# Layer-0 aggregation: sharing the one-hot encoding between ScalarE and VectorE, with an iota copy in spare PSUM columns and block addresses loaded one group ahead

A Trainium2 kernel in raw Bass, reviewed for correctness before it was run.

## The reference

~~~python
import numpy as np
import jax
import jax.numpy as jnp
def _softmax(x, axis=-1):
    return jax.nn.softmax(x, axis=axis)
def _gelu(x):
    return jax.nn.gelu(x, approximate=True)
def _silu(x):
    return jax.nn.silu(x)
def _sigmoid(x):
    return jax.nn.sigmoid(x)
def _layernorm(x, axis=-1, eps=1e-05):
    m = jnp.mean(x, axis=axis, keepdims=True)
    v = jnp.var(x, axis=axis, keepdims=True)
    return (x - m) / jnp.sqrt(v + eps)
def _scatter_add(tgt, idx, src, axis=0):
    return tgt.at[idx].add(src)
def _segment_sum(src, seg, n):
    return jax.ops.segment_sum(src, seg, n)
kernel_name = 'mk_gnn_resnorm_d2_gnn_r8_3cdf98'
def setup_inputs(seed: int=0):
    np.random.seed(seed)
    _w = jnp.asarray
    def _rec_inputs():
        import jax
        import jax.numpy as jnp
        _gk = jax.random.key(seed)
        x = -0.0003713 + 1 * jax.random.normal(jax.random.fold_in(_gk, 1), (12500, 256), jnp.float32)
        src = jax.random.randint(jax.random.fold_in(_gk, 2), (200000,), 0, 12500, jnp.int32)
        dst = jax.random.randint(jax.random.fold_in(_gk, 3), (200000,), 0, 12500, jnp.int32)
        _o = jnp.argsort(dst, stable=True)
        src = src[_o]
        dst = dst[_o]
        edge_type_64 = jax.random.randint(jax.random.fold_in(_gk, 12), (200000,), 0, 64, jnp.int32)
        return (x, src, dst, edge_type_64)
    x, src, dst, edge_type_64 = _rec_inputs()
    def _L0_gnn_setup():
        import jax, jax.numpy as jnp
        import numpy as np
        N_NODES = 6250
        N_EDGES = 62500
        IN_DIM = 256
        HID = 64
        HEADS = 4
        N_REL = 64
        key = jax.random.key(seed)
        ks = jax.random.split(key, 16)
        s = 0.02
        return {'node_features': jax.random.normal(ks[0], (N_NODES, IN_DIM), jnp.float32), 'edge_index': jax.random.randint(ks[1], (2, N_EDGES), 0, N_NODES, jnp.int32), 'edge_relations': jax.random.randint(ks[2], (N_EDGES,), 0, N_REL, jnp.int32), 'query_emb': jax.random.normal(ks[3], (IN_DIM,), jnp.float32), 'Wq': jax.random.normal(ks[4], (IN_DIM, HID * HEADS), jnp.float32) * s, 'bq': jnp.zeros((HID * HEADS,), jnp.float32), 'Wk': jax.random.normal(ks[5], (IN_DIM, HID * HEADS), jnp.float32) * s, 'bk': jnp.zeros((HID * HEADS,), jnp.float32), 'Wv': jax.random.normal(ks[6], (IN_DIM, HID * HEADS), jnp.float32) * s, 'bv': jnp.zeros((HID * HEADS,), jnp.float32), 'rel_w': jax.random.normal(ks[7], (N_REL, HID), jnp.float32) * s, 'Wo': jax.random.normal(ks[8], (HID * HEADS, IN_DIM), jnp.float32) * s, 'bo': jnp.zeros((IN_DIM,), jnp.float32), 'gamma': jnp.ones((IN_DIM,), jnp.float32), 'beta': jnp.zeros((IN_DIM,), jnp.float32)}
    _L0_gnn_all = _L0_gnn_setup()
    _L0_gnn_in = {k: v for k, v in _L0_gnn_all.items() if k in ('query_emb', 'Wq', 'bq', 'Wk', 'bk', 'Wv', 'bv', 'rel_w', 'Wo', 'bo', 'gamma', 'beta')}
    del _L0_gnn_all
    def _L1_gnn_setup():
        import jax, jax.numpy as jnp
        import numpy as np
        N = 1250
        E = 40000
        D = 256
        key = jax.random.key(seed)
        ks = jax.random.split(key, 10)
        s = 1.0 / np.sqrt(D)
        return {'x0': jax.random.normal(ks[0], (N, D), jnp.float32), 'edge_index': jax.random.randint(ks[1], (2, E), 0, N, jnp.int32), 'W1': jax.random.normal(ks[2], (D, D), jnp.float32) * s, 'b1': jax.random.normal(ks[3], (D,), jnp.float32) * s, 'W2': jax.random.normal(ks[4], (D, D), jnp.float32) * s, 'b2': jax.random.normal(ks[5], (D,), jnp.float32) * s, 'wa1': jax.random.normal(ks[6], (D,), jnp.float32) * s, 'ba1': jax.random.normal(ks[7], (1,), jnp.float32) * s, 'wa2': jax.random.normal(ks[8], (D,), jnp.float32) * s, 'ba2': jax.random.normal(ks[9], (1,), jnp.float32) * s}
    _L1_gnn_all = _L1_gnn_setup()
    _L1_gnn_in = {k: v for k, v in _L1_gnn_all.items() if k in ('W1', 'b1', 'W2', 'b2', 'wa1', 'ba1', 'wa2', 'ba2')}
    del _L1_gnn_all
    return {'x': x, 'src': src, 'dst': dst, 'edge_type_64': edge_type_64, 'L0_gnn_query_emb': _L0_gnn_in['query_emb'], 'L0_gnn_Wq': _L0_gnn_in['Wq'], 'L0_gnn_bq': _L0_gnn_in['bq'], 'L0_gnn_Wk': _L0_gnn_in['Wk'], 'L0_gnn_bk': _L0_gnn_in['bk'], 'L0_gnn_Wv': _L0_gnn_in['Wv'], 'L0_gnn_bv': _L0_gnn_in['bv'], 'L0_gnn_rel_w': _L0_gnn_in['rel_w'], 'L0_gnn_Wo': _L0_gnn_in['Wo'], 'L0_gnn_bo': _L0_gnn_in['bo'], 'L0_gnn_gamma': _L0_gnn_in['gamma'], 'L0_gnn_beta': _L0_gnn_in['beta'], 'L1_gnn_W1': _L1_gnn_in['W1'], 'L1_gnn_b1': _L1_gnn_in['b1'], 'L1_gnn_W2': _L1_gnn_in['W2'], 'L1_gnn_b2': _L1_gnn_in['b2'], 'L1_gnn_wa1': _L1_gnn_in['wa1'], 'L1_gnn_ba1': _L1_gnn_in['ba1'], 'L1_gnn_wa2': _L1_gnn_in['wa2'], 'L1_gnn_ba2': _L1_gnn_in['ba2']}
def reference(x, src, dst, edge_type_64, L0_gnn_query_emb, L0_gnn_Wq, L0_gnn_bq, L0_gnn_Wk, L0_gnn_bk, L0_gnn_Wv, L0_gnn_bv, L0_gnn_rel_w, L0_gnn_Wo, L0_gnn_bo, L0_gnn_gamma, L0_gnn_beta, L1_gnn_W1, L1_gnn_b1, L1_gnn_W2, L1_gnn_b2, L1_gnn_wa1, L1_gnn_ba1, L1_gnn_wa2, L1_gnn_ba2):
    import jax
    import jax.numpy as jnp
    def _L0_gnn_ref(node_features, edge_index, edge_relations, query_emb, Wq, bq, Wk, bk, Wv, bv, rel_w, Wo, bo, gamma, beta):
        import jax, jax.numpy as jnp
        import numpy as np
        N_NODES = 6250
        N_EDGES = 62500
        IN_DIM = 256
        HID = 64
        HEADS = 4
        N_REL = 64
        N = node_features.shape[0]
        D = rel_w.shape[1]
        H = Wq.shape[1] // D
        enh = node_features + 0.1 * query_emb[None, :]
        Q = (enh @ Wq + bq).reshape(N, H, D)
        K = (enh @ Wk + bk).reshape(N, H, D)
        V = (enh @ Wv + bv).reshape(N, H, D)
        src, dst = (edge_index[0], edge_index[1])
        rel = rel_w[edge_relations]
        mod_k = K[src] + 0.2 * rel[:, None, :]
        scores = jnp.einsum('ehd,ehd->eh', Q[dst], mod_k) / D ** 0.5
        seg_max = jax.ops.segment_max(scores, dst, num_segments=N)
        ex = jnp.exp(scores - seg_max[dst])
        denom = jax.ops.segment_sum(ex, dst, num_segments=N)
        w = ex / denom[dst]
        agg = jax.ops.segment_sum(w[:, :, None] * V[src], dst, num_segments=N)
        deg = jax.ops.segment_sum(jnp.ones((src.shape[0],), jnp.float32), dst, num_segments=N)
        msgs = jnp.where(deg[:, None, None] > 0, agg, V)
        out = msgs.reshape(N, H * D) @ Wo + bo
        x = out + node_features
        mu = jnp.mean(x, axis=-1, keepdims=True)
        var = jnp.var(x, axis=-1, keepdims=True)
        return (x - mu) / jnp.sqrt(var + 1e-05) * gamma + beta
    def _L1_gnn_ref(x0, edge_index, W1, b1, W2, b2, wa1, ba1, wa2, ba2):
        import jax, jax.numpy as jnp
        import numpy as np
        N = 1250
        E = 40000
        D = 256
        n = x0.shape[0]
        leaky = lambda v: jax.nn.leaky_relu(v, 0.2)
        x0_i = leaky(x0 @ W1 + b1)
        x0_j = leaky(x0 @ W2 + b2)
        a1 = x0_i @ wa1 + ba1[0]
        a2 = x0_j @ wa2 + ba2[0]
        row, col = (edge_index[0], edge_index[1])
        att = jax.nn.sigmoid(a1[row] + a2[col])
        msg = att[:, None] * x0_j[col]
        out = jax.ops.segment_sum(msg, row, num_segments=n)
        return out + x0
    edge_index = jnp.stack([src, dst])
    x = _layernorm(x + _L0_gnn_ref(x, edge_index, edge_type_64, L0_gnn_query_emb, L0_gnn_Wq, L0_gnn_bq, L0_gnn_Wk, L0_gnn_bk, L0_gnn_Wv, L0_gnn_bv, L0_gnn_rel_w, L0_gnn_Wo, L0_gnn_bo, L0_gnn_gamma, L0_gnn_beta), axis=-1)
    x = _layernorm(x + _L1_gnn_ref(x, edge_index, L1_gnn_W1, L1_gnn_b1, L1_gnn_W2, L1_gnn_b2, L1_gnn_wa1, L1_gnn_ba1, L1_gnn_wa2, L1_gnn_ba2), axis=-1)
    return x
_drawn_inputs = setup_inputs
def setup_inputs(seed=0):
    import zlib
    import numpy as np
    out = dict(_drawn_inputs(seed))
    spreads = {'L0_gnn_bq': (0.0, 0.8),
     'L0_gnn_bk': (0.0, 2.0),
     'L0_gnn_bv': (0.0, 0.1),
     'L0_gnn_bo': (0.0, 0.1),
     'L0_gnn_gamma': (1.0, 0.2),
     'L0_gnn_beta': (0.0, 0.1)}
    factors = {'L0_gnn_query_emb': 5.262,
     'L0_gnn_Wq': 8.0,
     'L0_gnn_Wk': 8.0,
     'L0_gnn_Wv': 2.92,
     'L0_gnn_rel_w': 64.0,
     'L1_gnn_b1': 8.0}
    for name, (base, spread) in spreads.items():
        noise = np.random.default_rng([zlib.crc32(name.encode()), seed]).standard_normal(out[name].shape)
        drawn = base * np.exp(spread * noise) if base else spread * noise
        out[name] = jnp.asarray(drawn.astype(out[name].dtype))
    for name, factor in factors.items():
        out[name] = (out[name] * factor).astype(out[name].dtype)
    return out
~~~

## The kernel before

This version passed the check below.

Parts that the change does not touch are left out, as marked.

~~~python
import concourse.bass as bass
from concourse import mybir
from contextlib import ExitStack
fp32 = mybir.dt.float32
bf16 = mybir.dt.bfloat16
i32 = mybir.dt.int32
ALU = mybir.AluOpType
ACT = mybir.ActivationFunctionType
AX = mybir.AxisListType
P = 128
N = 12500
E = 200000
D = 256
H = 4
DH = D // H
R = 64
NB = -(-N // P)
LAST_ROWS = N - (NB - 1) * P
T = -(-E // P)
U = 4
V = 4
TURN = U * V
LAG = 2
RING = 32
LANDING = RING // U
TG = -(-T // U)
LEAD = 5
ATT_RING = 8
KV_RING = 5
SPREAD = 3
X_RING = 6
DEEP = 10
G = -(-(T + NB - 1) // TURN) * V
QUARTER = G // 4
S = G * U
BANKS = -(-S // 512)
C = S // P
AW = D + H
XW = D + 4
LOGN = 18
FREE = 11
F = (1 << LOGN) // P
NODE_BITS = 14
NODE_MASK = (1 << NODE_BITS) - 1
KEY_BIAS = 1 << 30
PAD_NODE = NB * P - 1
EPS = 1e-5
LOWEST = -1.0e30
# ... lines 49 to 59 left out
MERGES, MERGED_AT, MERGED_IN = plan_merges()
# ... lines 61 to 86 left out
def early(b, n=2):
    return isinstance(b, int) and b < n
def skewed(eng, stages, step=None):
    deepest = max(lag for lag, _ in stages)
    first = -(-(deepest + 4) // 4) * 4
# ... lines 92 to 107 left out
def rows_of(b):
    return LAST_ROWS if isinstance(b, int) and b == NB - 1 else P
def blocks_of(nc, eng, places, g):
    at = (g % QUARTER) * U
    return nc.values_load_multi_w_load_instructions(
# ... lines 113 to 119 left out
def gnn_kernel(nc, x, src, dst, edge_type, query, wq, bq, wk, bk, wv, bv, rel_w, wo, bo, gamma, beta,
               w1, b1, w2, b2, wa1, ba1, wa2, ba2, out):
    with ExitStack() as ctx:
        def sb(name, shape, dt=fp32):
            return ctx.enter_context(nc.sbuf_tensor(name, shape, dt))
        def dram(name, shape, dt=fp32):
            return nc.dram_tensor(name, shape, dt, kind="Internal").ap()
# ... lines 127 to 142 left out
        with ExitStack() as layer0:
            t["other0"] = layer0.enter_context(nc.sbuf_tensor("other0", [P, S], i32))
            t["places0"] = layer0.enter_context(nc.sbuf_tensor("places0", [P, S // 4], i32))
            t["score"] = layer0.enter_context(nc.sbuf_tensor("score", [P, S * H], fp32))
            t["keys"] = [layer0.enter_context(nc.sbuf_tensor(f"keys{u}", [P, F], i32)) for u in range(2)]
            t["two_signs"] = layer0.enter_context(nc.sbuf_tensor("two_signs", [P, 8], fp32))
# ... lines 149 to 160 left out
        with ExitStack() as middle:
            t["score"] = middle.enter_context(nc.sbuf_tensor("scratch", [P, 16 * D], fp32))
# ... lines 163 to 166 left out
def project(nc, t, query, wq, bq, wk, bk, wv, bv):
    x, tab, ident, ones = t["x"], t["node_tab"], t["ident"], t["ones"]
    with ExitStack() as ctx:
        def sb(name, shape, dt=fp32):
            return ctx.enter_context(nc.sbuf_tensor(name, shape, dt))
        def pb(name, shape):
            return [ctx.enter_context(nc.psum_tensor(f"{name}{u}", shape, fp32)) for u in range(2)]
        def sem(name):
            t["spent"].append(ctx.enter_context(nc.semaphore(name)))
# ... lines 176 to 283 left out
        def _(dve):
            pair = [keys[0][:, :].bitcast(fp32), keys[1][:, :].bitcast(fp32)]
            def sort():
# ... lines 287 to 302 left out
                for k in range(1, FREE + 1):
# ... lines 304 to 310 left out
                    dve.wait_ge(key_step, done)
                    dve.tensor_scalar(v, v, -1.0, None, ALU.mult).then_inc(key_step, 1)
                    done += 1
                    yield
                    if k == FREE:
                        dve.wait_ge(key_step, done)
                        dve.tensor_scalar(z, z, sign[:, 0:1], None, ALU.mult).then_inc(key_step, 1)
                        done += 1
                        yield
# ... lines 320 to 348 left out
def build_steps(nc, t, layer):
    with ExitStack() as ctx:
        def sb(name, shape, dt=fp32):
            return ctx.enter_context(nc.sbuf_tensor(f"{name}_{layer}", shape, dt))
        def sem(name):
            t["spent"].append(ctx.enter_context(nc.semaphore(f"{name}_{layer}")))
# ... lines 355 to 370 left out
        ps_tile = ctx.enter_context(nc.psum_tensor(f"ps_tile_{layer}", [P, BANKS * 4, P], fp32))
        ps_val = [ctx.enter_context(nc.psum_tensor(f"ps_val{k}_{layer}", [P, 4, P], fp32)) for k in range(BANKS)]
# ... lines 373 to 516 left out
def edge_scores(nc, t, rel_w):
    with ExitStack() as ctx:
        def sb(name, shape, dt=fp32):
            return ctx.enter_context(nc.sbuf_tensor(name, shape, dt))
        def pb(name, shape, dt=fp32):
            return ctx.enter_context(nc.psum_tensor(name, shape, dt))
        def sem(name):
            t["spent"].append(ctx.enter_context(nc.semaphore(name)))
# ... lines 525 to 534 left out
        rows_in, rows_used = [nc.alloc_semaphore(name=f"s_rows_in{u}") for u in range(KV_RING)], sem("s_rows_used")
# ... lines 536 to 545 left out
        def _(sp):
            sp.dma_start(rel_in[:, :], rel_w).then_inc(weights_in, 16)
            def spread(g):
                if g >= SPREAD:
                    sp.wait_ge(hot_ready, g - SPREAD + 1)
                sp.dma_start(apart[g % SPREAD][:, :, :, :].rearrange("p n k e -> p n (k e)"),
                             t["what_rows"][:, g * U:(g + 1) * U, :].rearrange("n k e -> n (k e)").partition_broadcast(P))\
# ... lines 553 to 555 left out
            for g in range(G):
# ... lines 557 to 561 left out
                if g == MERGED_AT + 24:
                    sp.wait_ge(keys_out, 16)
                    sp.dma_start(t["local0"], t["local0_in"]).then_inc(local_in, 16)
                sp.wait_ge(rows_in[g % KV_RING], 16 * U * (g // KV_RING + 1))
                sp.dma_start(t["v_edges"][g * U * P:(g + 1) * U * P, :].rearrange("(k p) d -> p k d", p=P),
# ... lines 567 to 571 left out
        def _(pool):
            nc.gpsimd.iota(minus_p[:, :], [[1, 1]], base=0, channel_multiplier=-1,
                           allow_small_or_imprecise_dtypes=True).then_inc(minus_ready, 1)
            for g in range(G):
# ... lines 576 to 578 left out
                for k in range(U):
                    pool.indirect_dma_start(out=rows[g % KV_RING][:, k, :], out_offset=None, in_=t["kv_rows"],
                                            in_offset=bass.IndirectOffsetOnAxis(ap=t["other0"][:, g * U + k:g * U + k + 1], axis=0))\
                        .then_inc(rows_in[g % KV_RING], 16)
        @block.scalar
        def _(act):
# ... lines 585 to 587 left out
            for g in range(G):
                act.wait_ge(spread_in[g % SPREAD], 16 * (g // SPREAD + 1))
                nc.scalar.activation(apart[g % SPREAD][:, :, :, :], apart[g % SPREAD][:, :, :, :], ACT.Abs,
                                     bias=minus_p[:, 0:1]).then_inc(apart_ready, 1)
                act.wait_ge(apart_ready, g + 1)
                if g >= 2:
                    act.wait_ge(picked, g - 1)
                nc.scalar.activation(hot[g % 2][:, :, :, :], apart[g % SPREAD][:, :, :, :], ACT.Relu,
                                     scale=-1.0, bias=t["ones"][:, 0:1]).then_inc(hot_ready, 1)
                for f, (at, _) in enumerate(MERGES):
                    q = g - at - 4
                    if 0 <= q < 4:
                        act.wait_ge(flipped, 4 * f + q + 1)
                        nc.scalar.copy(pair[0][:, q * 512:(q + 1) * 512], ps_flip[:, q % 2, :]).then_inc(flip_copied, 1)
        @block.vector
        def _(dve):
            def halves(now, distance, first, end):
                return (z[:, first:end].rearrange("p (n two d) -> p n two d", two=2, d=distance) for z in (pair[now], pair[1 - now]))
            def merge():
                flips, done, now = 0, 0, MERGES[0][1]
                for k in range(FREE + 1, LOGN + 1):
                    for q in range(4):
                        v = pair[now][:, q * F // 4:(q + 1) * F // 4]
                        if done:
                            dve.wait_ge(exchanged, done)
                        dve.tensor_scalar(v, v, two_signs[:, k - FREE - 1:k - FREE], None, ALU.mult).then_inc(to_flip, 1)
                        yield
                    yield
# ... lines 616 to 673 left out
        def _(pe):
            pe.wait_ge(rel_ready, 1)
            for g in range(G):
                blocks = blocks_of(nc, pe, t["places0"], g)
                pe.wait_ge(hot_ready, g + 1)
                if g >= 2:
                    pe.wait_ge(picked_used, g - 1)
                for k in range(U):
                    nc.tensor.matmul(ps_rel[g % 2][:, k, :], hot[g % 2][0:R, 1, k, :], rel_02[:, :], start=True, stop=True)
                for k in range(U):
                    last = nc.tensor.matmul(ps_q[g % 2][:, k, :], hot[g % 2][:, 0, k, :],
                                            t["node_tab"][:, bass.ds(blocks[k] * AW, D)], start=True, stop=True)
                last.then_inc(picked, 1)
                for f, (at, source) in enumerate(MERGES):
                    q = g - at - 2
                    if 0 <= q < 4:
                        pe.wait_ge(to_flip, 4 * f + q + 1)
# ... lines 691 to 696 left out
def softmax_numerators(nc, t):
    with ExitStack() as ctx:
        def sb(name, shape, dt=fp32):
            return ctx.enter_context(nc.sbuf_tensor(name, shape, dt))
        def sem(name):
            t["spent"].append(ctx.enter_context(nc.semaphore(name)))
            return t["spent"][-1]
        W = S * H
        tab = t["node_tab"]
        y, fwd, bwd = tab[:, 0:W], tab[:, W:2 * W], tab[:, 2 * W:3 * W]
        loc, valid, pen = (tab[:, 3 * W + k * S:3 * W + (k + 1) * S] for k in range(3))
        score = t["score"]
        def by_edge(v):
# ... lines 710 to 721 left out
        ps_y = [ctx.enter_context(nc.psum_tensor(f"ps_y{u}", [P, H, P], fp32)) for u in range(2)]
        ps_rows = ctx.enter_context(nc.psum_tensor("ps_rows", [P, 4 * 512], fp32))
        ps_carry = ctx.enter_context(nc.psum_tensor("ps_carry", [P, 2, C, H], fp32))
# ... lines 725 to 733 left out
        def _(pe):
            ident = t["ident"]
            for c in range(C):
                last = nc.tensor.transpose(ps_rows[:, c * P:(c + 1) * P], t["local0"][:, c * P:(c + 1) * P], ident[:, :])
            last.then_inc(loc_turned, 1)
            for c in range(C):
# ... lines 740 to 774 left out
        def _(pool):
            for c in range(C):
                cols = slice(c * P * H, (c + 1) * P * H)
                pool.wait_ge(less_max, c + 1)
                if c == 0:
                    nc.gpsimd.memset(tab[:, 3 * W:], 0.0)
                nc.gpsimd.memset(fwd[:, cols], 0.0)
                nc.gpsimd.memset(bwd[:, cols], 0.0)
        @block.scalar
        def _(act):
# ... lines 785 to 787 left out
            nc.scalar.activation(by_head(restart[:, 0:W])[:, :, :, 1:P], differs[:, :, 1:P].unsqueeze(2).broadcast_to([P, C, H, P - 1]),
                                 ACT.Copy, scale=LOWEST).then_inc(restart_ready, 1)
            for k in range(2):
                act.wait_ge(nodes_turned, k + 1)
                nc.scalar.copy(rows[2 + k], ps_rows[0:H, 0:S]).then_inc(nodes_copied, 1)
            act.wait_ge(reach_ready, 1)
            nc.scalar.activation(cont_pen, cont[:, 0:S], ACT.Copy, scale=-LOWEST, bias=LOWEST).then_inc(pens_ready, 1)
            for k in range(2):
                act.wait_ge(reach_ready, 2 + k)
                nc.scalar.activation(reach[k], reach[k], ACT.Copy, scale=-LOWEST, bias=LOWEST).then_inc(pens_ready, 1)
            for k in range(2):
                act.wait_ge(ends_turned, k + 1)
# ... lines 800 to 806 left out
        def _(dve):
# ... lines 808 to 810 left out
            dve.tensor_tensor(differs[:, :, 1:P], other[:, :, 1:P], other[:, :, 0:P - 1], ALU.not_equal).then_inc(differs_ready, 1)
            step(dve.tensor_scalar(valid, loc, 0.0, None, ALU.is_ge))
            step(dve.scalar_tensor_tensor(valid, loc, float(P - 1), valid, ALU.is_le, ALU.mult))
            step(dve.tensor_scalar(pen, valid, 1.0, -LOWEST, ALU.subtract, ALU.mult))
# ... lines 815 to 820 left out
            for k, edge, none in ((2, P - 1, 2.0), (3, 0, 1.0)):
                shape = [P, C, H]
                at = by_edge(loc)[:, :, edge:edge + 1].broadcast_to(shape)
                step(dve.tensor_scalar(ends[:, k, :, :], at, none, None, ALU.add))
                step(dve.tensor_tensor(ends[:, k, :, :], ends[:, k, :, :], by_edge(valid)[:, :, edge:edge + 1].broadcast_to(shape), ALU.mult))
                step(dve.tensor_scalar(ends[:, k, :, :], ends[:, k, :, :], none, None, ALU.subtract))
            dve.sem_inc(nodes_ready, 1)
            dve.wait_ge(y_copied, C)
# ... lines 829 to 834 left out
            leave_end, leave_start, last_node, first_node = rows
            step(dve.tensor_tensor(cont[:, 1:S], first_node[:, 1:S], last_node[:, 0:S - 1], ALU.is_equal))
            step(dve.tensor_tensor(first_node[:, :], first_node[:, :], last_node[:, :], ALU.is_equal))
            dve.sem_inc(reach_ready, 1)
            step(dve.tensor_tensor(reach[0], first_node, cont[:, 0:S], ALU.mult))
# ... lines 840 to 842 left out
            step(dve.tensor_copy(ends[:, 1, :, :], by_head(bwd)[:, :, :, 0]))
            dve.sem_inc(ends_ready, 1)
            dve.wait_ge(pens_ready, 3)
            dve.memset(carry[0][:, 0:1], LOWEST)
            step(dve.memset(carry[1][:, S - 1:S], LOWEST))
            dve.wait_ge(ends_copied, 1)
            step(dve.tensor_tensor_scan(leave_end[:, :], reach[0], leave_end[:, :], LOWEST, ALU.add, ALU.max))
            step(dve.tensor_tensor(carry[0][:, 1:S], leave_end[:, 0:S - 1], cont_pen[:, 1:S], ALU.add))
            dve.wait_ge(ends_copied, 2)
            step(dve.tensor_tensor_scan(leave_start[:, ::-1], reach[1][:, ::-1], leave_start[:, ::-1], LOWEST, ALU.add, ALU.max))
            step(dve.tensor_tensor(carry[1][:, 0:S - 1], leave_start[:, 1:S], cont_pen[:, 1:S], ALU.add))
            dve.sem_inc(carry_ready, 1)
            dve.wait_ge(carry_turned, 1)
            for k, edge in ((0, 0), (1, P - 1)):
                step(dve.tensor_copy(ends[:, k, :, :], by_head(y)[:, :, :, edge]))
                step(dve.tensor_tensor(by_head(y)[:, :, :, edge], by_head(y)[:, :, :, edge], ps_carry[:, k, :, :], ALU.max))
            step(dve.tensor_tensor_scan(fwd, restart[:, 0:W], y, LOWEST, ALU.add, ALU.max))
            step(dve.tensor_tensor_scan(bwd[:, ::-1], restart[:, W:0:-1], y[:, ::-1], LOWEST, ALU.add, ALU.max))
            for k, edge in ((0, 0), (1, P - 1)):
                step(dve.tensor_copy(by_head(y)[:, :, :, edge], ends[:, k, :, :]))
            for c in range(C + 1):
                if c < C:
                    cols = slice(c * P * H, (c + 1) * P * H)
                    dve.tensor_tensor(fwd[:, cols], fwd[:, cols], bwd[:, cols], ALU.max).then_inc(maxed, 1)
                if c:
                    cols = slice((c - 1) * P * H, c * P * H)
                    dve.wait_ge(maxed, c)
                    dve.tensor_tensor(y[:, cols], y[:, cols], fwd[:, cols], ALU.subtract).then_inc(less_max, 1)
            for c in range(C):
                dve.wait_ge(w_turned, c + 1)
                dve.memset(y[:, c * P * H:(c + 1) * P * H], 0.0).then_inc(emptied, 1)
            dve.wait_ge(emptied, C)
def aggregate(nc, t):
    with ExitStack() as ctx:
        def sb(name, shape, dt=fp32):
            return ctx.enter_context(nc.sbuf_tensor(name, shape, dt))
        def sem(name):
            return ctx.enter_context(nc.semaphore(name))
        tab = t["node_tab"]
        hot = [sb(f"a_hot{u}", [P, U, P]) for u in range(4)]
        far = [sb(f"a_far{u}", [P, U, P], bf16) for u in range(3)]
        terms = [sb(f"a_terms{u}", [P, U, AW]) for u in range(DEEP)]
        ps_sum = [ctx.enter_context(nc.psum_tensor(f"ps_sum{u}", [P, U, 512], fp32)) for u in range(2)]
        rows_in, weights_put, weighed = [sem(f"a_rows_in{u}") for u in range(DEEP)], sem("a_weights_put"), sem("a_weighed")
        far_ready, hot_ready, summed, added = sem("a_far_ready"), sem("a_hot_ready"), sem("a_summed"), sem("a_added")
        block = ctx.enter_context(nc.Block())
        @block.sync
        def _(sp):
            for g in range(G):
                if g >= DEEP:
                    sp.wait_ge(summed, g - DEEP + 1)
                sp.dma_start(terms[g % DEEP][:, :, 0:D],
                             t["v_edges"][g * U * P:(g + 1) * U * P, :].rearrange("(k p) d -> p k d", p=P)).then_inc(rows_in[g % DEEP], 16)
        @block.gpsimd
        def _(pool):
            for spent in t["spent"]:
                pool.sem_clear(spent)
            for g in range(G):
                pool.wait_ge(rows_in[g % DEEP], 16 * (g // DEEP + 1))
                weight = t["score"][:, g * U * H:(g + 1) * U * H].rearrange("p (k h) -> p k h", h=H)
                by_head = terms[g % DEEP][:, :, 0:D].rearrange("p k (h d) -> p k h d", h=H)
                nc.gpsimd.tensor_tensor(by_head, by_head, weight.unsqueeze(3).broadcast_to([P, U, H, DH]), ALU.mult).then_inc(weighed, 1)
        @block.scalar
        def _(act):
            def measure(g):
                if g >= 3:
                    act.wait_ge(hot_ready, g - 2)
                for k in range(U):
                    at = g * U + k
                    last = nc.scalar.activation(far[g % 3][:, k, :], t["iota"][:, :], ACT.Abs, scale=-1.0, bias=t["local0"][:, at:at + 1])
                last.then_inc(far_ready, 1)
            def put_weights(g):
                if g >= DEEP:
                    act.wait_ge(summed, g - DEEP + 1)
                nc.scalar.copy(terms[g % DEEP][:, :, D:AW],
                               t["score"][:, g * U * H:(g + 1) * U * H].rearrange("p (k h) -> p k h", h=H)).then_inc(weights_put, 1)
            def encode(g):
                if g >= 4:
                    act.wait_ge(summed, g - 3)
                act.wait_ge(far_ready, g + 1)
                nc.scalar.activation(hot[g % 4][:, :, :], far[g % 3][:, :, :], ACT.Relu, scale=-1.0, bias=t["ones"][:, 0:1]).then_inc(hot_ready, 1)
            measure(0)
            for g in range(G):
                if g + 1 < G:
                    measure(g + 1)
                encode(g)
                put_weights(g)
        @block.vector
        def _(dve):
            for g in range(G):
                blocks = blocks_of(nc, dve, t["places0"], g)
                dve.wait_ge(summed, g + 1)
                for k in range(U):
                    acc = tab[:, bass.ds(blocks[k] * AW, AW)]
                    if g * U + k:
                        dve.wait_ge(added, g * U + k)
                    dve.tensor_tensor(acc, acc, ps_sum[g % 2][:, k, 0:AW], ALU.add).then_inc(added, 1)
            dve.wait_ge(added, G * U)
        @block.tensor
        def _(pe):
            for g in range(G):
                pe.wait_ge(hot_ready, g + 1)
                pe.wait_ge(weights_put, g + 1)
                pe.wait_ge(weighed, g + 1)
                if g >= 2:
                    pe.wait_ge(added, (g - 1) * U)
                for k in range(U):
                    last = nc.tensor.matmul(ps_sum[g % 2][:, k, 0:AW], hot[g % 4][:, k, :], terms[g % DEEP][:, k, :],
                                            start=True, stop=True)
                last.then_inc(summed, 1)
def update_nodes(nc, t, wo, bo, gamma, beta, w1, b1, w2, b2, wa1, ba1, wa2, ba2):
    with ExitStack() as ctx:
        def sb(name, shape, dt=fp32):
            return ctx.enter_context(nc.sbuf_tensor(name, shape, dt))
        def ring(name, shape, n=4):
            return [sb(f"{name}{u}", shape) for u in range(n)]
        def pb(name, shape):
            return [ctx.enter_context(nc.psum_tensor(f"{name}{u}", shape, fp32)) for u in range(2)]
        def sem(name):
            return ctx.enter_context(nc.semaphore(name))
        tab, ident, ones_h = t["node_tab"], t["ident"], t["ones_h"]
        slots = tab[:, 0:NB * AW].rearrange("p (b w) -> p b w", w=AW)
        w_o, w_12 = sb("w_o", [P, 2, D]), sb("w_12", [P, 2, 2 * D])
        wide = {n: sb(f"wide_{n}", [P, D]) for n in ("gamma", "beta", "wa1", "wa2")}
        ba = sb("ba", [P, 2])
        b_row, b_rest = (sb(f"n_b_row{k}", [3 * D // P, P])[:, :] for k in range(2))
        b_part = [sb(f"n_b_part{k}", [3 * D // P, P], bf16)[:, :] for k in range(3)]
        b_parts = sb("b_parts6", [3, 3 * D], bf16)
        over, alone = sb("n_over", [P, NB, H]), sb("n_alone", [P, NB])
        x_in, v_in = ring("n_x", [P, D], X_RING), ring("n_v", [P, D])
        msg, y, z, x1 = ([t["score"][:, (4 * k + u) * D:(4 * k + u + 1) * D] for u in range(4)] for k in range(4))
        msg_t, x1_t = ring("n_msg_t", [P, 2, P]), ring("n_x1_t", [P, 2, P])
        hx, small = ring("n_hx", [P, D + XW]), ring("n_small", [P, 24], 8)
        eps = sb("n_eps", [P, 1])
        ps_msg, ps_x1, ps_o, ps_h = pb("ps_msg", [P, 2, P]), pb("ps_x1", [P, 2, P]), pb("ps_o", [P, D]), pb("ps_h", [P, 2 * D])
        biases_in, w_o_in = sem("n_biases_in"), sem("n_w_o_in")
        weights_in, pads_set, b_parts_in, pool_step = sem("n_weights_in"), sem("xj_pads_set"), nc.alloc_semaphore(name="n_b_parts_in"), sem("pool_step6")
        v_loaded, x_loaded = [sem(f"n_v_loaded{u}") for u in range(4)], [sem(f"n_x_loaded{u}") for u in range(X_RING)]
        xj_stored = [sem(f"xj_stored{u}") for u in range(4)]
        over_ready, divided, msg_ready, y_ready, y_stats = (sem(f"n_{n}") for n in ("over_ready", "divided", "msg_ready", "y_ready", "y_stats"))
        y_var, y_over, y_normed, z_stats, z_var = (sem(f"n_{n}") for n in ("y_var", "y_over", "y_normed", "z_stats", "z_var"))
        z_over, x1_ready, a1_ready, xj_ready = (sem(f"n_{n}") for n in ("z_over", "x1_ready", "a1_ready", "xj_ready"))
        msg_t_ready, y_std, z_std, doubled, x1_t_ready, leaked = (sem(f"n_{n}") for n in ("msg_t_ready", "y_std", "z_std", "doubled", "x1_t_ready", "leaked"))
        fifth_ready, y_shift, z_shift = sem("n_fifth_ready"), sem("n_y_shift"), sem("n_z_shift")
        msg_turned, o_ready, x1_turned, h_ready = (sem(f"n_{n}") for n in ("msg_turned", "o_ready", "x1_turned", "h_ready"))
        z_scaled, z_moved, z_ready = sem("n_z_scaled"), sem("n_z_moved"), sem("n_z_ready")
        block = ctx.enter_context(nc.Block())
        def live(b):
            return 0 <= b < NB
        @block.sync
        def _(sp):
            for k, b in enumerate((bo, b1, b2)):
                sp.dma_start(b_row[2 * k:2 * k + 2, :], b.rearrange("(a n) -> a n", n=P)).then_inc(biases_in, 16)
            sp.dma_start(w_o[:, :, :], wo.rearrange("(c p) n -> p c n", p=P)).then_inc(w_o_in, 16)
# ... lines 997 to 1009 left out
            for n, a in (("gamma", gamma), ("beta", beta), ("wa1", wa1), ("wa2", wa2)):
                sp.dma_start(wide[n][:, :], a.partition_broadcast(P)).then_inc(weights_in, 16)
            for k, (w, a) in enumerate(((w1, ba1), (w2, ba2))):
                sp.dma_start(w_12[:, :, k * D:(k + 1) * D], w.rearrange("(c p) n -> p c n", p=P)).then_inc(weights_in, 16)
                sp.dma_start(ba[:, k:k + 1], a.partition_broadcast(P)).then_inc(weights_in, 16)
            for i in range(1, NB + 12):
                if live(i - 12):
# ... lines 1017 to 1019 left out
                    sp.dma_start(t["xj_rows"][b * P:b * P + r, :], hx[b % 4][0:r, D:D + XW]).then_inc(xj_stored[b % 4], 16)
                if live(i) and i >= 3:
                    load_v(i)
                    load_x(i)
# ... lines 1024 to 1046 left out
        def _(act):
            act.wait_ge(pads_set, 5)
            def fifth(b):
                act.wait_ge(h_ready, b + 1)
                if b >= 4:
                    act.wait_ge(xj_ready, b - 3)
                    act.wait_ge(xj_stored[b % 4], 16 * (b // 4))
                nc.scalar.activation(hx[b % 4][:, 0:2 * D], ps_h[b % 2][:, :], ACT.Copy, scale=0.2).then_inc(fifth_ready, 1)
            def copy_x1_t(b):
                act.wait_ge(x1_turned, b + 1)
# ... lines 1057 to 1059 left out
            def root_z(b):
                act.wait_ge(z_var, b + 1)
                nc.scalar.activation(small[b % 8][:, 18:19], small[b % 8][:, 15:16], ACT.Sqrt, bias=eps[:, 0:1]).then_inc(z_std, 1)
            def double(b):
                act.wait_ge(x1_ready, b + 1)
                nc.scalar.activation(tab[:, b * AW:b * AW + D], x1[b % 4], ACT.Copy, scale=2.0).then_inc(doubled, 1)
            def root_y(b):
                act.wait_ge(y_var, b + 1)
                nc.scalar.activation(small[b % 8][:, 16:17], small[b % 8][:, 13:14], ACT.Sqrt, bias=eps[:, 0:1]).then_inc(y_std, 1)
            def copy_msg_t(b):
                act.wait_ge(msg_turned, b + 1)
# ... lines 1071 to 1073 left out
            def normalise_z(b):
                act.wait_ge(z_shift, b + 1)
                if b >= 4:
                    act.wait_ge(x1_turned, b - 3)
                    act.wait_ge(doubled, b - 3)
                nc.scalar.activation(x1[b % 4], z[b % 4], ACT.Identity, scale=small[b % 8][:, 19:20], bias=small[b % 8][:, 21:22])\
                    .then_inc(x1_ready, 1)
            def normalise_y(b):
                act.wait_ge(y_shift, b + 1)
                nc.scalar.activation(y[b % 4], y[b % 4], ACT.Identity, scale=small[b % 8][:, 17:18], bias=small[b % 8][:, 20:21])\
                    .then_inc(y_normed, 1)
            for i in range(NB + 9):
# ... lines 1086 to 1129 left out
        def _(dve):
            den = slots[:, :, D:AW]
            dve.tensor_scalar(alone[:, :].unsqueeze(2), den[:, :, 0:1], 0.0, None, ALU.is_equal).then_inc(over_ready, 1)
            dve.tensor_scalar(over[:, :, :], den, 0.5, None, ALU.max).then_inc(over_ready, 1)
            dve.wait_ge(over_ready, 2)
            dve.reciprocal(over[:, :, :], over[:, :, :]).then_inc(over_ready, 1)
# ... lines 1136 to 1156 left out
            def divide(b):
                if b >= 4:
                    dve.wait_ge(msg_turned, b - 3)
                dve.tensor_tensor(msg[b % 4].rearrange("p (h d) -> p h d", h=H), tab[:, b * AW:b * AW + D].rearrange("p (h d) -> p h d", h=H),
                                  over[:, b, :].unsqueeze(2).broadcast_to([P, H, DH]), ALU.mult).then_inc(divided, 1)
            def invert_z(b):
# ... lines 1163 to 1201 left out
def attend(nc, t):
    with ExitStack() as ctx:
        def sb(name, shape, dt=fp32):
            return ctx.enter_context(nc.sbuf_tensor(name, shape, dt))
        def sem(name):
            return ctx.enter_context(nc.semaphore(name))
        tab = t["node_tab"]
        rows = sb("t_rows", [P, RING * XW])
        slots, needs = sb("t_slots", [P, S // 4], i32), sb("t_needs", [P, S // 16], i32)
# ... lines 1211 to 1213 left out
        ps_sum = [ctx.enter_context(nc.psum_tensor(f"ps_xsum{u}", [P, U, D], fp32)) for u in range(4)]
        ps_a1 = ps_sum[3][0:NB, 0, 0:P]
        ps_ends = ps_sum[2][0:1, 0:2, :].rearrange("p k e -> p (k e)")[:, 0:C * P // U]
        ps_steps = [ps_sum[u][:, :, :].rearrange("p k (two e) -> p (k two) e", e=P) for u in range(2)]
        halves = ((0, 8), (8, C))
        rows_in, a1_in = [sem(f"t_rows_in{u}") for u in range(LANDING)], [sem(f"t_a1_in{u}") for u in range(ATT_RING)]
        a1_turned, a1_staged, a1_spread, a1_copied, a1_stored = (sem(f"t_a1_{n}") for n in ("turned", "staged", "spread", "copied", "stored"))
        att_ready, hot_att_ready, summed, added = sem("att_ready"), sem("hot_att_ready"), sem("t_summed"), sem("t_added")
        landed, freed, table_step = sem("t_landed"), sem("t_freed"), sem("t_table_step")
        slots_set, needs_set, ends_spread, ends_summed, ends_set = (sem(f"t_{n}") for n in ("slots_set", "needs_set", "ends_spread", "ends_summed", "ends_set"))
        block = ctx.enter_context(nc.Block())
        @block.sync
        def _(sp):
            for n, (lo, hi) in enumerate(halves):
                sp.wait_ge(a1_copied, n + 1)
                sp.dma_start(t["a1_rows"][lo * P:hi * P, :].rearrange("(c p) e -> p c e", p=P), a1_steps[:, lo:hi, :]).then_inc(a1_stored, 16)
            sp.wait_ge(a1_stored, 2 * 16)
            sp.wait_ge(ends_set, 1)
            for j in range(TG):
                sp.wait_ge(rows_in[j % LANDING], 16 * U * (j // LANDING + 1))
                sp.sem_inc(landed, 1)
                if 0 <= j - 4 < TG - LANDING:
                    end = sp.value_load(ends[0:1, j - 4:j - 3], min_val=U, max_val=S)
                    sp.wait_ge(summed, end)
                    sp.sem_inc(freed, 1)
        @block.gpsimd
        def _(pool):
            for j in range(TG):
                if j >= LANDING:
                    pool.wait_ge(freed, j - LANDING + 1)
                for tile in range(j * U, (j + 1) * U):
                    at = tile % RING * XW
                    pool.indirect_dma_start(out=rows[:, at:at + XW], out_offset=None, in_=t["xj_rows"],
                                            in_offset=bass.IndirectOffsetOnAxis(ap=t["other1"][:, tile:tile + 1], axis=0))\
                        .then_inc(rows_in[j % LANDING], 16)
        @block.scalar
        def _(act):
            act.wait_ge(a1_turned, 1)
            nc.scalar.copy(a1_stage[:, :], ps_a1).then_inc(a1_staged, 1)
            for n, (lo, hi) in enumerate(halves):
                act.wait_ge(a1_spread, n + 1)
                nc.scalar.copy(a1_steps[:, lo:hi, :], ps_steps[n][:, 0:hi - lo, :]).then_inc(a1_copied, 1)
            def load_a1(g):
                if g >= ATT_RING:
                    act.wait_ge(summed, (g - ATT_RING + 1) * U)
                act.dma_start(att[g % ATT_RING][:, :, :].rearrange("p k e -> p (k e)"),
                              t["a1_rows"][g * U:(g + 1) * U, :].rearrange("k e -> (k e)").partition_broadcast(P)).then_inc(a1_in[g % ATT_RING], 16)
# ... lines 1261 to 1278 left out
        def _(dve):
# ... lines 1280 to 1282 left out
            dve.tensor_scalar(needs[:, :], needs[:, :], TG - 1, 1, ALU.min, ALU.add).then_inc(needs_set, 1)
            dve.tensor_scalar(slots[:, :], slots[:, :], RING - 1, None, ALU.bitwise_and).then_inc(slots_set, 1)
            step(dve.tensor_tensor(ends_at[:, :], t["tile_end1"][:, :, 1], t["tile_base"][:, :], ALU.add))
            dve.tensor_tensor(ends_diag[:, :, :], t["ident"][:, U - 1::U].unsqueeze(1).broadcast_to([P, C, P // U]),
# ... lines 1287 to 1295 left out
            def add(g, k, block):
                acc = tab[:, bass.ds(block * AW, D)]
                dve.wait_ge(summed, g * U + k - k % 2 + 2)
                if g * U + k:
                    dve.wait_ge(added, g * U + k)
                dve.tensor_tensor(acc, acc, ps_sum[g % 4][:, k, :], ALU.add).then_inc(added, 1)
            for g in range(G + 3):
                if g >= 3:
# ... lines 1304 to 1311 left out
        def _(pe):
# ... lines 1313 to 1318 left out
            pe.wait_ge(ends_spread, 1)
            nc.tensor.matmul(ps_ends, t["ones"][:, 0:1], ends_diag[:, :, :], start=True, stop=True).then_inc(ends_summed, 1)
            pe.wait_ge(a1_copied, 2)
            pe.wait_ge(ends_set, 1)
            pe.wait_ge(slots_set, 1)
            for g in range(G):
                slot = slots_of(nc, pe, slots, g)
                for k in range(U):
# ... lines 1327 to 1329 left out
                    nc.tensor.matmul(ps_sum[g % 4][:, k, :], att[g % ATT_RING][:, k, :], rows[:, bass.ds(slot[k] * XW, D)], start=True, stop=True)\
                        .then_inc(summed, 1)
def finish(nc, t):
    with ExitStack() as ctx:
        def sem(name):
            return ctx.enter_context(nc.semaphore(name))
        tab = t["node_tab"]
        y = [ctx.enter_context(nc.sbuf_tensor(f"f_y{u}", [P, D], fp32)) for u in range(8)]
        small = [ctx.enter_context(nc.sbuf_tensor(f"f_small{u}", [P, 16], fp32)) for u in range(8)]
        eps, eps_set = ctx.enter_context(nc.sbuf_tensor("f_eps", [P, 1], fp32)), sem("f_eps_set")
# ... lines 1340 to 1353 left out
        def _(act):
            act.wait_ge(eps_set, 1)
            def root(b):
                act.wait_ge(var_ready, b + 1)
                nc.scalar.activation(small[b % 8][:, 8:9], small[b % 8][:, 7:8], ACT.Sqrt, bias=eps[:, 0:1]).then_inc(std_ready, 1)
            def store(b):
                if b % 2:
# ... lines 1361 to 1370 left out
        def _(dve):
            dve.memset(eps[:, :], EPS).then_inc(eps_set, 1)
            def measure(b):
                dve.bn_stats(small[b % 8][:, 0:6], tab[:, b * AW:b * AW + D]).then_inc(spread, 1)
            def invert(b):
                dve.wait_ge(std_ready, b + 1)
# ... lines 1377 to 1391 left out
_INS = ["x", "src", "dst", "edge_type_64", "L0_gnn_query_emb", "L0_gnn_Wq", "L0_gnn_bq", "L0_gnn_Wk", "L0_gnn_bk",
        "L0_gnn_Wv", "L0_gnn_bv", "L0_gnn_rel_w", "L0_gnn_Wo", "L0_gnn_bo", "L0_gnn_gamma", "L0_gnn_beta",
        "L1_gnn_W1", "L1_gnn_b1", "L1_gnn_W2", "L1_gnn_b2", "L1_gnn_wa1", "L1_gnn_ba1", "L1_gnn_wa2", "L1_gnn_ba2"]
def kernel(**inputs):
# ... lines 1396 to 1400 left out
    for name in _INS:
        a = _np.ascontiguousarray(inputs[name])
        arrays[f"in_{name}"] = a
        args.append(nc.dram_tensor(f"in_{name}", a.shape, mybir.dt.from_np(a.dtype), kind="ExternalInput").ap())
    out = nc.dram_tensor("out", (N, D), fp32, kind="ExternalOutput").ap()
# ... lines 1406 to 1409 left out
~~~

## The change

The aggregation phase builds four one-hot tiles per group on ScalarE. The change moves the fourth tile of every odd group to VectorE, which makes it with one `is_equal` against an iota held in the unused last 128 columns of a `ps_sum[1]` bank. VectorE encodes four groups ahead, in a slot where that bank is not being written. It also loads and lowers the next group's accumulator addresses between the adds, so that the register work is off the critical path.

~~~diff
--- before.py
+++ after.py
@@ -884,8 +884,12 @@
         terms = [sb(f"a_terms{u}", [P, U, AW]) for u in range(DEEP)]
         ps_sum = [ctx.enter_context(nc.psum_tensor(f"ps_sum{u}", [P, U, 512], fp32)) for u in range(2)]
         rows_in, weights_put, weighed = [sem(f"a_rows_in{u}") for u in range(DEEP)], sem("a_weights_put"), sem("a_weighed")
         far_ready, hot_ready, summed, added = sem("a_far_ready"), sem("a_hot_ready"), sem("a_summed"), sem("a_added")
+        iota_put, last_hot = sem("a_iota_put"), sem("a_last_hot")
+        ps_iota = ps_sum[1][:, U - 1, 512 - P:512]
+        def by_act(g):
+            return U - g % 2
         block = ctx.enter_context(nc.Block())
         @block.sync
         def _(sp):
             for g in range(G):
@@ -906,9 +910,9 @@
         def _(act):
             def measure(g):
                 if g >= 3:
                     act.wait_ge(hot_ready, g - 2)
-                for k in range(U):
+                for k in range(by_act(g)):
                     at = g * U + k
                     last = nc.scalar.activation(far[g % 3][:, k, :], t["iota"][:, :], ACT.Abs, scale=-1.0, bias=t["local0"][:, at:at + 1])
                 last.then_inc(far_ready, 1)
             def put_weights(g):
@@ -919,30 +923,51 @@
             def encode(g):
                 if g >= 4:
                     act.wait_ge(summed, g - 3)
                 act.wait_ge(far_ready, g + 1)
-                nc.scalar.activation(hot[g % 4][:, :, :], far[g % 3][:, :, :], ACT.Relu, scale=-1.0, bias=t["ones"][:, 0:1]).then_inc(hot_ready, 1)
+                nc.scalar.activation(hot[g % 4][:, 0:by_act(g), :], far[g % 3][:, 0:by_act(g), :], ACT.Relu, scale=-1.0, bias=t["ones"][:, 0:1]).then_inc(hot_ready, 1)
             measure(0)
             for g in range(G):
                 if g + 1 < G:
                     measure(g + 1)
                 encode(g)
                 put_weights(g)
         @block.vector
         def _(dve):
+            def sums_of(g):
+                sums = [tab[:, bass.ds(block * AW, AW)] for block in blocks_of(nc, dve, t["places0"], g)]
+                for acc in sums:
+                    dve.lower_ap(acc)
+                return sums
+            def encode_last(g):
+                at = g * U + U - 1
+                if g >= 4:
+                    dve.wait_ge(summed, g - 3)
+                dve.tensor_scalar(hot[g % 4][:, U - 1, :], ps_iota, t["local0"][:, at:at + 1], None, ALU.is_equal).then_inc(last_hot, 1)
+            dve.tensor_copy(ps_iota, t["iota"][:, :]).then_inc(iota_put, 1)
+            dve.wait_ge(iota_put, 1)
+            encode_last(1)
+            encode_last(3)
+            sums = sums_of(0)
             for g in range(G):
-                blocks = blocks_of(nc, dve, t["places0"], g)
-                dve.wait_ge(summed, g + 1)
-                for k in range(U):
-                    acc = tab[:, bass.ds(blocks[k] * AW, AW)]
+                for k, acc in enumerate(sums):
                     if g * U + k:
                         dve.wait_ge(added, g * U + k)
+                    if k == 0:
+                        dve.wait_ge(summed, g + 1)
                     dve.tensor_tensor(acc, acc, ps_sum[g % 2][:, k, 0:AW], ALU.add).then_inc(added, 1)
+                    if k == 0 and g % 2 and g + 4 < G:
+                        encode_last(g + 4)
+                    if k == 1 and g + 1 < G:
+                        following = sums_of(g + 1)
+                sums = following
             dve.wait_ge(added, G * U)
         @block.tensor
         def _(pe):
             for g in range(G):
                 pe.wait_ge(hot_ready, g + 1)
+                if g % 2:
+                    pe.wait_ge(last_hot, g // 2 + 1)
                 pe.wait_ge(weights_put, g + 1)
                 pe.wait_ge(weighed, g + 1)
                 if g >= 2:
                     pe.wait_ge(added, (g - 1) * U)
~~~

## The check

The check is the build for the chip, then a run in the instruction-level simulator with its race detector on. The run must end, and the outputs must be finite and agree with the reference within bounds. The ways it can end:

A. it passes
B. a data race: two accesses to the same memory (SBUF, PSUM or DRAM) that nothing orders, a PSUM bank conflict among them
C. a semaphore race: a wait that different increments can meet, or an increment or clear that is not ordered with a wait and can change what the wait sees
D. deadlock or hang: instructions wait on each other for ever, whether the build finds the cycle, the simulator stops, or the run times out
E. NaN or inf turns up in an output or on the way
F. wrong values: finite, but they differ from the reference by more than the check allows
G. a read of memory that was never written or still holds another tile's data, or an access out of bounds
H. the build refuses the kernel: no space, an operand or instruction that the hardware rules do not allow, or a check of the builder such as low-precision accumulation
I. the chip stops the program with an error

## The review, before the run

**Sizes.** T = 1563, NB = 98 and G = 416, so G is even. The two `ps_sum` tensors of [P, 4, 512] fp32 take all eight banks. `ps_iota` is columns 384:512 of the last bank of `ps_sum[1]`. The matmuls write columns 0:260 of that bank, so no bytes overlap. `start=True` clears the written-bits of the bank but not its data, so the iota survives. The old kernel already packs several started matmuls or transposes into one bank and reads them all.

**One-hot values.** ScalarE computes relu(1 - |local0 - iota|), and VectorE computes `is_equal` on the same integers. Both give 1.0 or 0.0. In odd groups ScalarE writes and reads only slices 0:3 of `far`, so no stale slice is read.

**`hot` ring.** Slots 1 and 3 serve only odd groups. `encode_last(g)` waits `summed >= g - 3`, so group g-4's matmuls have finished reading the slot. ScalarE and VectorE write disjoint slices.

**`last_hot` counts.** Groups 1, 3, 5, … give increments 1, 2, 3, …, and PE waits for `g // 2 + 1`, which matches. The last call is at g = 411 for group 415. That makes 208 increments for 208 odd groups.

**Deadlock.** `encode_last(g + 4)` waits for `summed >= g + 1`, which VectorE has already waited for before the add at k = 0. PE at g = 5 needs the third increment, issued during VectorE's group 1, and that depends only on PE's group 1. There is no cycle.

**Accumulator addresses.** `following` is set at k = 1 and swapped in after k = 3. At most eight block values are live. `following` is not reassigned in the last trip and is not used afterwards. The `added` chain still orders every read-modify-write of `tab`. `lower_ap` and the register count are small build risks.

**Semaphores.** Two more are allocated while Pool clears the spent ones. The allocator's order is not shown, so a small risk remains.

**The iota's bank, steady state.** At odd g, VectorE has waited `summed >= g + 1`, so PE's write of this bank for g is complete. The next write is by group g+2, which waits `added >= (g + 1) * U`. That increment comes from add (g, 3), which follows `encode_last(g + 4)` in VectorE's in-order queue. This is ordered.

**The iota's bank, prologue.** This place deserves the least trust. VectorE runs the copy, then `encode_last(1)`, then `encode_last(3)`, and both encodes read `ps_iota`. PE at g = 1 waits `last_hot >= 1`, which only the first encode must satisfy. It has no `added` wait, because that begins at g = 2. `hot_ready`, `weights_put` and `weighed` come from engines that do not wait on VectorE here.

So the matmul for g = 1, k = 3 writes this bank with nothing ordering it after the read by `encode_last(3)`. The columns differ, but the bank and all four quadrants are the same. The Trainium skill's page "PSUM — Partial Sum Buffer" says that TensorE and VectorE may not touch one bank and quadrant together even at different columns, and that guarding must be by bank.

In time the two are probably far apart. The encodes take well under a microsecond each, and group 1 must first wait for loads and Pool multiplies. A detector that looks only at overlap in time would stay silent. One that asks what orders two accesses to a bank would report it. Waiting for `last_hot >= 2` at g = 1 would close the gap.

Chances: A 0.39, B 0.48, C 0.03, D 0.02, E 0.01, F 0.02, G 0.02, H 0.03, I 0.00.

Forecast: B

## The result

The version failed with a data race.

~~~text
PsumBankConflict: PSUM bank conflict (core 0): PE WRITE(ps_sum1) and the earlier DVE READ(ps_sum1) both use PSUM bank 7, partitions 0-31, and nothing orders them: the earlier instruction is DVE instruction #2024 and engine PE is only synchronized with DVE instructions through #2023. Two engines may not access one 2048-byte PSUM bank within the same 32-partition quadrant at the same time, reads included and whether or not their bytes overlap (here partitions 0-127 on DVE and 0-127 on PE): the bank is one single-ported RAM per partition and the hardware does not arbitrate. On trn2 the NEFF runs to completion and NRT reports TRAINIUM_NC_ERROR_TYPE_PSUM_COLLISION (NRT_EXEC_COMPLETED_WITH_ERR, code 1004), a colliding read can return corrupted data and a colliding Activation or DVE write is mostly dropped; measured for every pairing of a PE write, an Activation read or write and a DVE read or write in one block, clean across quadrants and across banks. Order the two with a semaphore wait, or put them on different banks. (neuron-cc's scheduler fences such pairs, in a pass concourse does not run; Tile serializes the accesses to each PSUM bank.)
Prior Instruction I-40499 : DVE TensorScalarPtr out=[dt.float32@a_hot3_set+384:[[512, 128], [1, 128]]] in=[dt.float32@ps_sum1_set+1920:[[2048, 128], [1, 128]], dt.float32@keys0_set+15:[[2048, 128], [1, 1]]] op0=AluOpType.is_equal reverse0=False op1=AluOpType.bypass reverse1=False apply_transpose=False is_tensor_scalar_addr=False is_scalar_tensor_tensor=False is_tensor_tensor_scan=False negate_second_output=False  update:S[a_last_hot]++1
Current Instruction I-58400 :  PE Matmult out=[dt.float32@ps_sum1_set+1536:[[2048, 128], [1, 260]]] in=[dt.float32@a_terms1_set+780:[[1040, 128], [1, 260]], dt.float32@a_hot1_set+384:[[512, 128], [1, 128]]] start_tensor_calc=True stop_tensor_calc=True tile_size=(128, 128) tile_position=(0, 0)  update:S[a_summed]++1
~~~

## The repair

A later version passed the same check. Against the failing version:

~~~diff
--- before.py
+++ after.py
@@ -960,19 +960,19 @@
                     if k == 1 and g + 1 < G:
                         following = sums_of(g + 1)
                 sums = following
             dve.wait_ge(added, G * U)
         @block.tensor
         def _(pe):
             for g in range(G):
                 pe.wait_ge(hot_ready, g + 1)
                 if g % 2:
-                    pe.wait_ge(last_hot, g // 2 + 1)
+                    pe.wait_ge(last_hot, max(g // 2 + 1, 2))
                 pe.wait_ge(weights_put, g + 1)
                 pe.wait_ge(weighed, g + 1)
                 if g >= 2:
                     pe.wait_ge(added, (g - 1) * U)
                 for k in range(U):
                     last = nc.tensor.matmul(ps_sum[g % 2][:, k, 0:AW], hot[g % 4][:, k, :], terms[g % DEEP][:, k, :],
                                             start=True, stop=True)
                 last.then_inc(summed, 1)
 def update_nodes(nc, t, wo, bo, gamma, beta, w1, b1, w2, b2, wa1, ba1, wa2, ba2):
~~~

## Why

The new code puts a copy of the iota into `ps_iota = ps_sum[1][:, U - 1, 512 - P:512]`. Each [P, 512] fp32 slice of `ps_sum[1]` fills one bank, so the iota lies in the bank that the k = 3 matmul of every odd group writes, in columns 0:260. The bytes never overlap, but the bank and all four quadrants are shared. Every VectorE read of the iota therefore has to be ordered against every such matmul.

Before its loop VectorE makes two of those reads:

- `encode_last(1)`, whose completion brings `last_hot` to 1.
- `encode_last(3)`, whose completion brings it to 2.

On the PE side, group 1 waits `pe.wait_ge(last_hot, g // 2 + 1)`, which is 1. That is the right number for the data, because group 1's matmul needs only `hot[1]`. It says nothing of the second read. The wait on `added` starts at g = 2. The `hot_ready`, `weights_put` and `weighed` waits are met by ScalarE and Pool, which in the printed code wait for nothing from VectorE up to group 1 of this phase. So PE may issue group 1's matmuls while `encode_last(3)` is still reading.

The two instructions in the message can be counted out:

- **The DVE read.** It takes its scalar from column 15, which is 3 * 4 + 3, so it is `encode_last(3)`. It writes `a_hot3` at 384, slice 3. Its input is `ps_sum1` at 1920 = 3 * 512 + 384, the iota.
- **The PE write.** It goes to `ps_sum1` at 1536 = 3 * 512, so k = 3. It reads `a_terms1` and `a_hot1`, so g is 1 modulo 10 and 1 modulo 4. Any such group after the first, the next being 21, has an `added` wait that lies behind the prologue in VectorE's queue. Only g = 1 remains.

"engine PE is only synchronized with DVE instructions through #2023" fits this. No VectorE instruction lies between the two encodes in the code, so #2023 is `encode_last(1)`, the one that gives the first increment, and #2024 is `encode_last(3)`.

Later trips do not have the gap. At odd g, `encode_last(g + 4)` is issued after `dve.wait_ge(summed, g + 1)`, so the bank's write for g is over. It also precedes the remaining adds of g in VectorE's queue. The next matmul into this bank, in group g + 2, waits `added` up to (g + 1) * U, which the k = 3 add of g provides.

The repair changes one line, to `pe.wait_ge(last_hot, max(g // 2 + 1, 2))`. For g = 1 the bound rises from 1 to 2, for g = 3 it was already 2, and for later odd groups it is unchanged. The second increment comes with the completion of `encode_last(3)`, so both prologue reads are finished before PE touches the bank. This is a real ordering of the two accesses and not a way to quiet the check. It adds no cycle, because neither prologue encode waits on `summed` (both have g < 4). The repair has no other lines, and the version with it passed.

The evidence does not show whether the two instructions overlapped in time in the simulator. The message rests on missing order, not on an observed overlap. It also shows no wrong value: no comparison of outputs is printed for this run.

## On a chip

By the Trainium skill's page "PSUM — Partial Sum Buffer", a TensorE write and a VectorE read in the same bank and quadrant at the same time raise `PSUM_COLLISION`, even at different columns, and the colliding read mostly returns wrong data. Here that could spoil the one-hot tile `hot[3][:, 3, :]` and so group 3's sums. Whether the two would meet on a chip depends on timing that nothing shown settles: group 1's matmuls first wait for loads and Pool multiplies, so the overlap may seldom or never happen.

## The review in hindsight

The review forecast B and named the exact pair: `encode_last(3)` reading `ps_iota` against group 1's k = 3 matmul. The deciding step was to treat the prologue apart from the steady state. There it compared what PE waits for at g = 1, `last_hot >= 1` and no `added`, with the two reads VectorE makes before its loop. It then applied the rule by bank and not by column, after "no bytes overlap" had already been established. It also proposed the wait that the repair uses.

What held the forecast down to 0.48 was doubt over whether the detector goes by time or by order. The message answers that in its own words: "nothing orders them". The review's remark that the two are "probably far apart" is a guess about timing that the run neither confirms nor refutes.

## What to carry to other kernels

When spare columns of a PSUM bank are used for something else, every VectorE or ScalarE access to them must be ordered against the matmuls that write the same bank and quadrant, even though no byte is shared. Check the prologue separately: a loop's reuse wait often starts only some trips in (here `if g >= 2:`), so work done ahead of the loop may have nothing behind it. A semaphore count chosen so that the data is ready may be lower than the count that shows all earlier readers of the bank are done.
